# A change to a kernel

A Trainium2 kernel in raw Bass. Each change is traced through the code before it is run; then its result is given, and at the end why.

## The inputs

From the reference program:

~~~python
kernel_name = 'mk_early_fusion_d1_tok_img768_r4_9bf861'
~~~

The reference program's inputs, by name, type and shape:

~~~text
x: float32 [64, 3, 224, 224]
txt: float32 [64, 128, 192]
L0_tok_ln_w: float32 [768]
L0_tok_ln_b: float32 [768]
L0_tok_W: float32 [768, 192]
L0_tok_b: float32 [192]
L0_tok_pos_emd: float32 [1, 196, 192]
L0_attn_A_log: float32 [192, 16]
L0_attn_W_bc: float32 [32, 192]
L0_attn_b_bc: float32 [32]
L0_attn_W_1: float32 [1, 192]
L0_attn_b_1: float32 [1]
L0_attn_W_d: float32 [192, 1]
L0_attn_b_d: float32 [192]
L0_ffn_Wg: float32 [128, 192]
L0_ffn_e_bias: float32 [128]
L0_ffn_W_gate_up: float32 [128, 192, 928]
L0_ffn_W_down: float32 [128, 464, 192]
L0_ffn_Wsg: float32 [192, 928]
L0_ffn_Wsu: float32 [192, 928]
L0_ffn_Wsd: float32 [928, 192]
~~~

## The kernel

This version passes the check below. Parts that the changes do not touch are left out, as marked.

~~~python
from contextlib import ExitStack
import concourse.bass as bass
from concourse import mybir
F32 = mybir.dt.float32
BF16 = mybir.dt.bfloat16
U32 = mybir.dt.uint32
ALU = mybir.AluOpType
ACT = mybir.ActivationFunctionType
AX = mybir.AxisListType
B, L, D, N = 64, 324, 192, 16
IMG, TXT = 196, 128
PATCH, PC = 768, 6
ROWS = (98, 98, 128)
OFF = (0, 98, 196)
PAIRS = B // 2
T_ALL = B * L
LO, HI = 128, D - 128
E, CAP, TOPK = 128, 192, 6
HID, HC = 464, 116
NF = HID // HC
SHID = 928
NJ = SHID // HC
HALF = CAP // 2
# ... lines 24 to 29 stand in the diff
        self.v, self.p, self.h = v, p, h
    @classmethod
    def fixed(cls, n):
        return cls(n, n % 2, n // 2)
    def plus(self, k):
        return Turn(self.v + k, (self.p + k) % 2, self.h + (self.p + k) // 2)
def wait(eng, sem, value):
    if not (isinstance(value, int) and value <= 0):
        eng.wait_ge(sem, value)
def schedule(engine):
    at = []
    def put(piece, lag, k, **steps):
# ... lines 42 to 65 stand in the diff
    put("ln1_stats", -1, 0, dve=12.4, act=13.4)
    put("ln1_apply", -1, 0, dve=14.4, act=15.4)
    for k in range(2):
# ... lines 69 to 82 stand in the diff
    for k in range(2 * NJ):
        for n, piece in enumerate(("up_g", "up_u")):
            step = 6.6 + 0.8 * (2 * (k // 2 * 2 + n) + k % 2)
            put(piece, 2, k, pe=step, act=step + 0.6, dve=step + 0.8)
# ... lines 87 to 93 stand in the diff
    return [x for x in SCHEDULE[engine] if (PAIRS - 1 if x[0] in ("find_a", "find") else 0) <= i - x[1] < PAIRS]
def bank_uses(i):
    return [sum(BANK.get(kind) == bank for kind, _, _ in pieces("pe", i)) for bank in (WORK, SUMS)]
def use_number(i, before):
    def use(piece, k, ago=0):
        bank = BANK[piece]
        same = [(x[0], x[2]) for x in pieces("pe", i - ago) if BANK.get(x[0]) == bank]
        return before[bank] - (len(same) if ago else 0) + same.index((piece, k)) + 1
    return use
def run_bodies(eng, engine, body):
    before = [0, 0]
# ... lines 105 to 107 left out
        before = add(bank_uses(i), 1)
# ... lines 109 to 114 left out
    before = add(steady, LOOP_TO - LOOP_FROM)
    for i in range(LOOP_TO, LAST_BODY + 1):
        body(Turn.fixed(i), pieces(engine, i), use_number(i, before))
        before = add(bank_uses(i), 1)
# ... lines 119 to 129 stand in the diff
    def __init__(self, nc, ctx, ident, found):
        sb = lambda name, shape, dt=F32: ctx.enter_context(nc.sbuf_tensor(name, shape, dt))
        self.ident, (self.base, self.row) = ident, found
        self.slot = sb("slot", [E, CAP])
        self.lane = sb("lane", [E, 1])
        self.block_of = sb("block_of", [E, 2, CAP])
        self.ident_bf = sb("ident_bf", [128, 128], BF16)
        self.ones = sb("ones", [128, 128])
        self.zeros = sb("zeros", [128, XW])
        self.w_tok = sb("w_tok", [128, PC, D + 2])
        self.pos = sb("pos", [ROWS[0], 2, D])
        self.a_neg = sb("a_neg", [128, 2, N])
        self.wbc = sb("wbc", [128, 3, 96])
# ... lines 143 to 150 stand in the diff
        self.ws_u = sb("ws_u", [128, 3, SHID])
        self.ws_d = sb("ws_d", [HC, NJ, D])
        two = lambda name, shape, dt=F32, n=2: [sb(f"{name}{p}", shape, dt) for p in range(n)]
        self.x_in = sb("x_in", [128, 2, PC, IMG])
        self.x_sq = sb("x_sq", [128, PC, IMG])
        self.emb = sb("emb", [ROWS[0], 2, 2, 196])
        self.h = two("h", [128, 2, 3, D])
        self.h2 = two("h2_", [128, 2, 3, D])
        self.xn = sb("xn", [128, 2, 3, LO])
        self.xm = two("xm", [128, 3, 2, HI])
        self.x2 = sb("x2", [128, 2, 3, XW])
        self.moments = two("moments", [128, 6, 6])
        self.mean_var = two("mean_var", [128, 6, 2])
        self.xf = sb("xf", [128, 3, L])
        self.x2f = two("x2f", [128, 3, L])
        self.delta = two("delta", [128, 3, L])
# ... lines 167 to 175 stand in the diff
        self.th = sb("th", [HC, 2, L])
        self.ag = sb("ag", [HC, 2, L])
        self.inter = sb("inter", [HC, NJ, 2, L])
        self.gt = sb("gt", [128, 6, E])
# ... lines 180 to 182 left out
        self.stat = sb("stat", [128, 3, 6, 6])
        self.cnt = sb("cnt", [E, 2 * L])
        self.run = sb("run", [E, 1])
        self.ps = ctx.enter_context(nc.psum_tensor("ps", [128, 8, 512], F32))
def prepare(nc, ctx, a, out, dram_x, b):
    sem = lambda name: ctx.enter_context(nc.semaphore(name))
    counted, filled, made, loaded, prepared = sem("counted"), sem("filled"), sem("made"), sem("loaded"), sem("prepared")
    mean_full, bias_full, a_exp, padded = sem("mean_full"), sem("bias_full"), sem("a_exp"), sem("padded")
    with ExitStack() as tmp:
        sb = lambda name, shape, dt=F32: tmp.enter_context(nc.sbuf_tensor(name, shape, dt))
        w_raw = b.x_in[:].rearrange("p b c t -> p (b c t)")[:, 0:PC * D].rearrange("p (c d) -> p c d", c=PC)
        small = b.x_sq[:].rearrange("p c t -> p (c t)")
        ln_w, ln_b = small[:, 0:PC], small[:, PC:2 * PC]
        b1 = small[:, 14:15]
# ... lines 197 to 205 stand in the diff
            (b1, a["b_1"].broadcast_to([128, 1])),
            (b.wd[:, 0:1], a["w_d"][0:LO]), (b.bd[:, 0:1], a["b_d"][0:LO]),
            (b.e_bias[:], a["e_bias"].broadcast_to([128, E])), (b.ws_d[:], a["ws_d"]),
            (b.wg[:, 0, :], a["wg_t"][0:LO]), (b.ws_g[:, 0, :], a["ws_g"][0:LO]), (b.ws_u[:, 0, :], a["ws_u"][0:LO]),
        ]
        for half in range(2):
            at = slice(HI * half, HI * half + HI)
# ... lines 213 to 218 left out
            col = slice(64 + 16 * half, 65 + 16 * half)
            loads += [(b.wbc[:, half, col], a["w_1"][0:LO]), (b.wbc[at, 2, col], a["w_1"][LO:D])]
            for c in range(2):
                col = slice(32 * c + 16 * half, 32 * c + 16 * half + 16)
# ... lines 223 to 227 left out
        with nc.Block() as block:
            @block.gpsimd
            def _(pool):
                nc.gpsimd.iota(slot_int, [[1, CAP]], base=0, channel_multiplier=0).then_inc(counted, 1)
                nc.gpsimd.iota(lane_int, [[0, 1]], base=0, channel_multiplier=B).then_inc(counted, 1)
                pool.wait_ge(filled, len(zero_tiles))
# ... lines 234 to 245 stand in the diff
                for to, source in loads[0::2]:
                    sp.dma_start(to, source).then_inc(loaded, 16)
                for k in range(2):
                    rows = slice(T_ALL + HALF * k, T_ALL + HALF * k + HALF)
                    sp.dma_start(dram_x[rows], b.zeros[0:HALF, 0:XW]).then_inc(padded, 16)
                    sp.dma_start(out[rows], b.zeros[0:HALF, 0:D]).then_inc(padded, 16)
                sp.wait_ge(padded, 64)
            @block.vector
            def _(dve):
                done = [0]
                def step(ins):
                    done[0] += 1
                    ins.then_inc(prepared, 1)
                    dve.wait_ge(prepared, done[0])
# ... lines 260 to 270 left out
                for c in range(PC):
                    step(nc.vector.tensor_scalar(b.xf[:].rearrange("p a b -> p (a b)")[:, 128 * c:128 * c + 128],
                                                 b.ones[:], ln_b[:, c:c + 1], None, ALU.mult))
                dve.wait_ge(mean_full, 1)
                step(nc.vector.tensor_tensor(b.w_tok[:, :, 0:D], b.w_tok[:, :, 0:D],
                                             b.ps[:, 0, 0:D].unsqueeze(1).broadcast_to([128, PC, D]), ALU.subtract))
                dve.wait_ge(bias_full, 1)
# ... lines 278 to 289 stand in the diff
            def _(act):
                act.wait_ge(filled, len(zero_tiles))
                for to, source in loads[1::2]:
                    act.dma_start(to, source).then_inc(loaded, 16)
                act.wait_ge(loaded, 16 * len(loads))
                nc.scalar.activation(b.a_neg[:], b.a_neg[:], ACT.Exp).then_inc(a_exp, 1)
            @block.tensor
            def _(pe):
                pe.wait_ge(prepared, 3 + PC)
                for c in range(PC):
                    mm = nc.tensor.matmul(b.ps[:, 0, 0:D], mean_w, b.w_tok[:, c, 0:D], start=(c == 0), stop=(c == PC - 1))
                mm.then_inc(mean_full, 1)
                pe.wait_ge(prepared, 3 + 2 * PC)
                for c in range(PC):
# ... lines 304 to 316 stand in the diff
    txt_loaded = [sem(f"txt_loaded{p}") for p in range(2)]
    work_full, work_free = sem("work_full"), sem("work_free")
    sums_full, sums_free = sem("sums_full"), sem("sums_free")
    emb_var, emb_log, emb_r0, emb_done = sem("emb_var"), sem("emb_log"), sem("emb_r0"), sem("emb_done")
    ln_var = [sem(f"ln{k}_var") for k in (1, 2)]
    ln_log = [sem(f"ln{k}_log") for k in (1, 2)]
# ... lines 323 to 333 stand in the diff
    g_full, th_ready, g_used = sem("g_full"), sem("th_ready"), sem("g_used")
    u_full, inter_ready, out_ready = sem("u_full"), sem("inter_ready"), sem("out_ready")
# ... lines 336 to 342 stand in the diff
            self.eng, self.sem, self.base, self.n = eng, chains[name], LINKS[name] * t.v, start
        def __call__(self, ins, alone=False):
            self.n += 1
            ins.then_inc(self.sem, 1)
            self.eng.wait_ge(self.sem, self.base + self.n)
            if alone:
# ... lines 349 to 361 stand in the diff
                        wait(sp, resid_done, t.v - 1)
                        sp.dma_start(b.h[t.p][:, :, 2, :], a["txt"][bass.ds(t.v * 2, 2)].rearrange("b r d -> r b d")).then_inc(txt_loaded[t.p], 16)
                    elif kind == "store_out":
                        sp.wait_ge(sums_free, use("down", k))
                        sp.dma_start(token_rows(out, t, k), b.h2[t.p][0:ROWS[k], :, k, :]).then_inc(out_stored[t.p][k], 16)
                    elif kind == "store_mid":
                        sp.wait_ge(factor_ready, t.v + 1)
                        for c in range(3):
                            sp.dma_start(token_rows(dram_x, t, c), b.x2[0:ROWS[c], :, c, :]).then_inc(rows_stored, 16)
                        sp.wait_ge(cnt_ready, t.v + 1)
# ... lines 372 to 374 left out
            for p in range(2):
                for k in range(3):
                    sp.wait_ge(out_stored[p][k], 16 * PAIRS // 2)
            sp.wait_ge(rows_stored, 48 * PAIRS)
            sp.wait_ge(cnt_stored, 16 * PAIRS)
        @block.gpsimd
        def _(pool):
            def body(i, todo, use):
                for kind, lag, n in todo:
                    t = i.plus(-lag)
# ... lines 385 to 391 stand in the diff
                        pool.wait_ge(c_used, N * t.v + n + 1)
                        y = b.y[t.p][:]
                        if n == 1:
                            wait(pool, resid_done, t.v - 1)
                            nc.gpsimd.tensor_tensor(y, b.state[0][:], b.state[1][:], ALU.add).then_inc(y_added, 1)
                        else:
                            pool.wait_ge(y_added, 15 * t.v + n - 1)
                            nc.gpsimd.tensor_tensor(y, y, b.state[n % 4][:], ALU.add).then_inc(y_added, 1)
            run_bodies(pool, "pool", body)
        @block.scalar
        def _(act):
            def rsqrt_guess(m, rows, cols, var_sem, log_sem, out_sem, t):
                act.wait_ge(var_sem, t.v + 1)
                nc.scalar.activation(stat[0:rows, m, 5, 0:cols], stat[0:rows, m, 4, 0:cols], ACT.Ln).then_inc(log_sem, 1)
                act.wait_ge(log_sem, t.v + 1)
                nc.scalar.activation(stat[0:rows, m, 5, 0:cols], stat[0:rows, m, 5, 0:cols], ACT.Exp, scale=-0.5).then_inc(out_sem, 1)
            def body(i, todo, use):
                for kind, lag, k in todo:
                    t = i.plus(-lag)
# ... lines 411 to 424 stand in the diff
                        nc.scalar.activation(b.x_sq[:], b.x_in[:, k], ACT.Square).then_inc(sq_ready, 1)
                    elif kind == "emb":
                        act.wait_ge(sums_full, use(kind, k))
                        if k == 0:
                            wait(act, emb_done, t.v)
                        nc.scalar.activation(b.emb[:, k].rearrange("p a b -> p (a b)"), sums[0:ROWS[0], 0:392], ACT.Copy).then_inc(sums_free, 1)
# ... lines 431 to 435 left out
                    elif kind in ("ln1_apply", "ln2_apply"):
                        m = int(kind[2]) - 1
                        act.wait_ge(ln_scale[m], t.v + 1)
                        if m == 0:
                            wait(act, du_ready, t.v)
                            source, to, width = b.h[t.p], b.xn, LO
                        else:
                            wait(act, cnt_ready, t.v)
                            wait(act, rows_stored, 48 * t.v)
                            source, to, width = b.h2[t.p], b.x2, D
                        for q in range(2):
                            for c in range(3):
                                at = 3 * q + c
                                norm = {"scale": stat[:, m + 1, 3, at:at + 1], "bias": stat[:, m + 1, 2, at:at + 1]}
                                nc.scalar.activation(b.xm[m][:, c, q, :], source[:, q, c, LO:D], ACT.Identity, **norm)
                                last = nc.scalar.activation(to[:, q, c, 0:width], source[:, q, c, 0:width], ACT.Identity, **norm)
                        last.then_inc(ln_done[m], 1)
                    elif kind == "x1_turn":
                        act.wait_ge(work_full, use(kind, k))
                        if k == 0:
                            wait(act, du_ready, t.v)
                        nc.scalar.activation(b.xf[:, k, :], work[:, 0:L], ACT.Copy).then_inc(work_free, 1)
                    elif kind == "x2_turn":
                        act.wait_ge(work_full, use(kind, k))
                        if k == 0:
                            wait(act, u_full, 2 * NJ * (t.v - 1))
# ... lines 462 to 482 stand in the diff
                    elif kind == "gate":
                        act.wait_ge(work_full, use(kind, k))
                        if k == 0:
                            wait(act, factor_ready, t.v)
                        nc.scalar.activation(b.gt[0:98, 3 * k:3 * k + 2, :], work[0:98, 0:256].rearrange("p (k e) -> p k e", k=2), ACT.Tanh, scale=0.5)
                        nc.scalar.activation(b.gt[:, 3 * k + 2, :], work[:, 256:384], ACT.Tanh, scale=0.5).then_inc(work_free, 1)
                    elif kind == "up_g":
                        act.wait_ge(g_full, 2 * NJ * t.v + k + 1)
                        wait(act, g_used, 2 * NJ * t.v + k - 1)
                        nc.scalar.activation(b.th[:, k % 2], gu_ps[:, k % 2], ACT.Tanh, scale=0.5).then_inc(th_ready, 1)
            run_bodies(act, "act", body)
        @block.vector
        def _(dve):
            def newton(m, rows, cols, link):
                s = stat[0:rows, m, :, 0:cols]
                link(nc.vector.tensor_tensor(s[:, 0, :], s[:, 5, :], s[:, 5, :], ALU.mult))
                link(nc.vector.scalar_tensor_tensor(s[:, 1, :], s[:, 0, :], -0.5, s[:, 4, :], ALU.mult, ALU.mult))
                link(nc.vector.scalar_tensor_tensor(s[:, 3, :], s[:, 1, :], 1.5, s[:, 5, :], ALU.add, ALU.mult))
                return s[:, 3, :]
            def body(i, todo, use):
                for kind, lag, k in todo:
                    t = i.plus(-lag)
# ... lines 505 to 518 stand in the diff
                        ins = nc.vector.tensor_tensor(to[0:r, :, k, :], to[0:r, :, k, :], sums[0:r, 0:2 * D].rearrange("p (b d) -> p b d", b=2), ALU.add)
                        ins.then_inc(sums_free, 1)
                        if k == 2:
                            dve.wait_ge(sums_free, use(kind, k))
                            nc.vector.memset(stat[0:1, 0, 2, 4:5], 0.0).then_inc(out_ready, 1)
                    elif kind == "resid":
                        dve.wait_ge(work_full, use(kind, k))
# ... lines 526 to 529 left out
                        nc.vector.tensor_tensor(b.h2[t.p][0:r, :, k, LO:D], b.h[t.p][0:r, :, k, LO:D],
                                                work[0:r, 2 * LO:2 * LO + 2 * HI].rearrange("p (b d) -> p b d", b=2), ALU.add).then_inc(work_free, 1)
                        if k == 2:
                            dve.wait_ge(work_free, use(kind, k))
                            nc.vector.memset(stat[0:1, 0, 2, 5:6], 0.0).then_inc(resid_done, 1)
                    elif kind == "emb_stats":
                        dve.wait_ge(sums_free, use("emb", 1))
                        link = Chain(dve, "emb", t)
                        col = lambda c: b.emb[:, :, :, c:c + 1].rearrange("p b k c -> p (b k) c")[:, :, 0]
# ... lines 539 to 543 left out
                    elif kind == "emb_scale":
                        dve.wait_ge(emb_r0, t.v + 1)
                        wait(dve, resid_done, t.v - 1)
                        link = Chain(dve, "emb", t, 3)
                        r = newton(0, ROWS[0], 4, link).rearrange("p (b k) -> p b k", b=2).unsqueeze(3).broadcast_to([ROWS[0], 2, 2, D])
                        to = b.h[t.p][0:ROWS[0], :, 0:2, :]
                        link(nc.vector.tensor_tensor(to, b.emb[:, :, :, 0:D], r, ALU.mult))
                        nc.vector.tensor_tensor(to, to, b.pos[:].unsqueeze(1).broadcast_to([ROWS[0], 2, 2, D]), ALU.add).then_inc(emb_done, 1)
                    elif kind in ("ln1_stats", "ln2_stats"):
# ... lines 553 to 561 left out
                        link = Chain(dve, kind[:3], t)
# ... lines 563 to 565 left out
                        for at in range(6):
                            ins = nc.vector.bn_aggr(b.mean_var[m][:, at, :], b.moments[m][:, at, :])
                        link(ins)
                        nc.vector.tensor_scalar(stat[:, m + 1, 4, :], b.mean_var[m][:, :, 1], EPS, None, ALU.add).then_inc(ln_var[m], 1)
                    elif kind in ("ln1_apply", "ln2_apply"):
                        m = int(kind[2]) - 1
                        dve.wait_ge(ln_r0[m], t.v + 1)
# ... lines 573 to 596 stand in the diff
                            dve.wait_ge(work_free, use("gate", 1, 1))
                            link(nc.vector.tensor_scalar(b.gt[:], b.gt[:], 0.5, 0.5, ALU.mult, ALU.add))
                            link(nc.vector.tensor_tensor(b.ch[:], b.gt[:], b.e_bias[:].unsqueeze(1).broadcast_to([128, 6, E]), ALU.add), alone=True)
                        elif k == 1:
                            for c in range(6):
                                ins = nc.vector.max(b.top8[:, c, :], b.ch[:, c, :])
                            link(ins)
# ... lines 604 to 610 left out
                    elif kind == "weigh":
                        link = Chain(dve, "weigh", t, (0, 1)[k])
# ... lines 613 to 621 left out
                    elif kind == "count":
# ... lines 623 to 628 left out
                        for q in range(2):
                            if q == 1:
                                dve.wait_ge(block_step, t.v + 1)
                            ins = nc.vector.scalar_tensor_tensor(b.block_of[:, 0, :], b.slot[:], b.cnt[:, L * q + L - 1:L * q + L], b.block_of[:, 0, :], ALU.is_ge, ALU.add)
                            ins.then_inc((block_step, cnt_ready)[q], 1)
                    elif kind == "find_a":
# ... lines 635 to 637 left out
                        nc.vector.tensor_scalar(b.block_of[:, 1, :], b.block_of[:, 0, :], b.lane[:, 0:1], None, ALU.add).then_inc(find_ready, 1)
                    elif kind == "find":
                        dve.wait_ge(work_full, use(kind, k))
                        nc.vector.tensor_scalar(b.base[:], work[0:HALF, 0:2 * E].rearrange("p (q e) -> p q e", q=2), float(L), None, ALU.mult)
                        nc.vector.tensor_copy(b.row[:], work[0:HALF, 2 * E:4 * E].rearrange("p (q e) -> p q e", q=2)).then_inc(work_free, 1)
                    elif kind == "up_g":
                        dve.wait_ge(th_ready, 2 * NJ * t.v + k + 1)
                        wait(dve, inter_ready, 2 * NJ * t.v + k - 1)
                        nc.vector.scalar_tensor_tensor(b.ag[:, k % 2], b.th[:, k % 2], 1.0, gu_ps[:, k % 2], ALU.add, ALU.mult).then_inc(g_used, 1)
                    elif kind == "up_u":
# ... lines 648 to 651 left out
                        nc.vector.tensor_tensor(b.inter[:, k // 2, k % 2], b.ag[:, k % 2], gu_ps[:, k % 2], ALU.mult).then_inc(inter_ready, 1)
            run_bodies(dve, "dve", body)
        @block.tensor
        def _(pe):
            def up(weights, t, k):
# ... lines 657 to 670 stand in the diff
                    if BANK.get(kind) == WORK:
# ... lines 672 to 686 stand in the diff
                            mm = nc.tensor.matmul(sums[0:ROWS[k], D * q:D * q + D], b.inter[:, j, q, OFF[k]:OFF[k] + ROWS[k]], b.ws_d[:, j, :],
                                                  start=(j == 0), stop=(j == NJ - 1))
                        if q == 1:
                            mm.then_inc(sums_full, 1)
                    elif kind == "resid":
                        pe.wait_ge(y_added, 15 * (t.v + 1))
                        for q in range(3):
                            mm = nc.tensor.transpose(work[0:ROWS[k], 128 * q:128 * q + 128], b.y[t.p][:, q, OFF[k]:OFF[k] + ROWS[k]], b.ident[:])
                        mm.then_inc(work_full, 1)
                    elif kind in ("x1_turn", "x2_turn"):
# ... lines 697 to 699 left out
                        for c in range(3):
                            r = ROWS[c]
                            source = x[0:r, k, c, 0:LO] if k < 2 else b.xm[m][0:r, c].rearrange("p b d -> p (b d)")
                            mm = nc.tensor.transpose(work[:, OFF[c]:OFF[c] + r], source, b.ident[0:r, 0:r])
                        mm.then_inc(work_full, 1)
                    elif kind == "gate":
                        for c in range(3):
                            to, at = work[0:ROWS[c], E * c:E * c + E], slice(OFF[c], OFF[c] + ROWS[c])
                            nc.tensor.matmul(to, b.x2f[t.p][:, k, at], b.wg[:, 0, :], start=True, stop=False)
                            mm = nc.tensor.matmul(to, b.x2f[t.p][:, 2, at], b.wg[:, 1 + k, :], start=False, stop=True)
                        mm.then_inc(work_full, 1)
                    elif kind == "count":
                        pe.wait_ge(mask_ready, t.v + 1)
                        turned = work.bitcast(BF16)
                        for q in range(2):
                            for c in range(3):
                                r = ROWS[c]
                                mm = nc.tensor.transpose(turned[:, L * q + OFF[c]:L * q + OFF[c] + r], b.mask[0:r, 3 * q + c, :], b.ident_bf[0:r, 0:r])
                        mm.then_inc(work_full, 1)
                    elif kind == "find":
                        pe.wait_ge(find_ready, 2)
                        for c in range(2):
                            for q in range(2):
                                mm = nc.tensor.transpose(work[0:HALF, (2 * c + q) * E:(2 * c + q + 1) * E], b.block_of[:, c, HALF * q:HALF * q + HALF], b.ident[:])
                        mm.then_inc(work_full, 1)
                    elif kind in ("emb_a", "emb"):
                        pe.wait_ge(sq_ready, 2 * t.v + k + 1)
                        c = 0 if kind == "emb_a" else 1
                        at = slice(98 * c, 98 * c + 98)
                        for f in range(PC):
                            mm = nc.tensor.matmul(sums[0:98, 196 * c + D + 2:196 * c + D + 4], b.x_sq[:, f, at], b.ones[:, 0:2], start=(f == 0), stop=(f == PC - 1))
                        if c == 1:
                            mm.then_inc(sq_used, 1)
                        for f in range(PC):
                            mm = nc.tensor.matmul(sums[0:98, 196 * c:196 * c + D + 2], b.x_in[:, k, f, at], b.w_tok[:, f, :], start=(f == 0), stop=(f == PC - 1))
                        if c == 1:
                            mm.then_inc(sums_full, 1)
# ... lines 737 to 748 stand in the diff
                        up(b.ws_g, t, k).then_inc(g_full, 1)
                    elif kind == "up_u":
                        pe.wait_ge(g_used, 2 * NJ * t.v + k + 1)
                        up(b.ws_u, t, k).then_inc(u_full, 1)
            run_bodies(pe, "pe", body)
EXPERT_ORDER = [
    ("load_up", -1), ("token", -2), ("row", -3), ("up_g", 0), ("turn", -1), ("down", 1), ("load_down", -1),
# ... lines 756 to 769 left out
def phase2(nc, ctx, a, out, dram_x, dram_cnt, ident, found):
    sb = lambda name, shape, dt=F32: ctx.enter_context(nc.sbuf_tensor(name, shape, dt))
    sem = lambda name: ctx.enter_context(nc.semaphore(name))
    KC = D // 2
    base, row = found
    slot_int = sb("slot_int", [HALF, 2], U32)
    tokens = sb("tokens", [HALF, 2, E])
    two = lambda name, shape, dt=F32: [sb(f"{name}{p}", shape, dt) for p in range(2)]
# ... lines 778 to 791 left out
    ps = ctx.enter_context(nc.psum_tensor("e_ps", [128, 8, 512], F32))
# ... lines 793 to 812 left out
    with nc.Block() as block:
# ... lines 814 to 916 left out
        def _(pe):
            def apply(to_bank, t, first):
                for f in range(NF):
                    for c in range(2):
                        mm = nc.tensor.matmul(ps[0:HC, to_bank + f // 2, CAP * (f % 2):CAP * (f % 2) + CAP],
                                              w_up[t.p][:, c, first + HC * f:first + HC * f + HC], xgt[t.p][:, c, :], start=(c == 0), stop=(c == 1))
                return mm
            def body(i, todo):
                for kind, lag in todo:
                    t = i.plus(-lag)
                    if kind == "turn":
                        pe.wait_ge(x_gathered[t.p], 32 * t.h + 32)
                        wait(pe, xgt_ready, t.v)
                        for c in range(2):
                            for q in range(2):
                                mm = nc.tensor.transpose(ps[0:KC, 5, CAP * c + HALF * q:CAP * c + HALF * q + HALF], xg[t.p][:, q, KC * c:KC * c + KC], ident[0:HALF, 0:HALF])
                        mm.then_inc(turn_full, 1)
                    elif kind == "gate":
# ... lines 935 to 937 left out
                        for q in range(2):
                            for c in range(2):
                                mm = nc.tensor.matmul(ps[0:HALF, 6, q:q + 1], xgt[t.p][:, c, HALF * q:HALF * q + HALF], w_up[t.p][:, c, 2 * HID:2 * HID + 1], start=(c == 0), stop=(c == 1))
# ... lines 941 to 947 left out
                    elif kind == "down":
# ... lines 949 to 951 left out
                        for q in range(2):
                            for f in range(NF):
                                at = CAP * (f % 2) + HALF * q
                                mm = nc.tensor.matmul(ps[0:HALF, 4, D * q:D * q + D], inter[:, f // 2, at:at + HALF], w_down[t.p][:, f, :], start=(f == 0), stop=(f == NF - 1))
# ... lines 956 to 998 left out
~~~

## The check

Each version is built for the chip and then run in the instruction-level simulator with its race detector on. The run must end, and the outputs must be finite and agree with the reference within bounds. A version can fail by a data race, a semaphore race, a deadlock, NaN or inf, wrong values, a read of memory that it has not written, or a refusal by the build. The simulator fills memory that was never written with NaN and refuses most reads of bytes that still belong to an earlier tile.

## Change 1, to the kernel above

~~~diff
--- before.py
+++ after.py
@@ -24,6 +24,7 @@
 SCALE = 2.5
 EPS = 1e-5
 BIG = 3.0e38
+RESTART, SLOWEST = 1.0e30, 1.0e-20
 XW = D + 2
 class Turn:
     def __init__(self, v, p, h):
@@ -42,24 +43,27 @@
         if engine in steps:
             at.append((steps[engine], len(at), (piece, lag, k)))
     for n in range(N):
-        b, lag = 2 * (n - 2) + 1, 0
+        b, lag = 2 * n - 4, 0
         if b < 0:
             b, lag = b + 32, -1
-        put("fill_b", lag, n, pe=b, act=b + 1, pool=b + 2)
+        put("fill_b", lag, n, sp=b, pool=b + 3)
+        c, lag = 2 * n - 2.3, 0
+        if c < 0:
+            c, lag = c + 32, -1
+        put("load_c", lag, n, sp=c)
         d, lag = (2 * n - 1.5, 0) if n else (30.5, -1)
         put("decay", lag, n, act=d + 0.3)
         put("scan", 0, n, dve=2 * n)
-        put("fill_c", 0, n, pe=2 * n, dve=2 * n + 1.2, pool=2 * n + 2)
+        put("fill_c", 0, n, dve=2 * n + 1.2, pool=2 * n + 2)
     for k in range(3):
         put("down_a", 3, k, pe=0.1 + 2 * k)
         put("down", 3, k, pe=1.1 + 2 * k, dve=2.1 + 2 * k)
-        put("store_out", 3, k, sp=2.6 + 2 * k)
+        put("store_out", 3, k, sp=3.6 + 2 * k)
         put("resid", 1, k, pe=4.9 + 1.8 * k, dve=5.7 + 1.8 * k)
         put("x2_turn", 1, k, pe=15.2 + 1.1 * k, act=16.2 + 1.1 * k)
         put("x1_turn", -1, k, pe=18.2 + 1.1 * k, act=19.2 + 1.1 * k)
-        put("step_size", -1, k, pe=25.2 + k, act=26.2 + k)
     put("load_x", -2, 0, sp=1.5)
-    put("load_txt", -1, 0, sp=14)
+    put("load_txt", -1, 0, sp=10.2)
     put("ln2_stats", 1, 0, dve=10.3, act=11.3)
     put("ln2_apply", 1, 0, dve=12.3, act=13)
     put("emb_scale", -1, 0, dve=11.1)
@@ -69,14 +73,17 @@
         put("gate", 1, k, pe=22.1 + k, act=23.3 + k)
         put("emb_a", -2, k, pe=8.5 + 6 * k, act=7.5 + 5.2 * k)
         put("emb", -2, k, pe=9.5 + 5.85 * k, act=13.2 + 5.85 * k)
-    put("bc_values", -1, 0, pe=21.5, act=22.3, dve=23.4)
+    put("bc_values", -1, 0, pe=21.5, act=22.3, sp=22.9)
+    put("load_s", -1, 0, sp=24.1)
+    for k in range(2):
+        put("step_size", -1, k, act=26.2 + k)
     put("softplus", -1, 0, act=28.5, dve=29.2)
     for k in range(3):
         put("choose", 2, k, dve=1.3 + k)
     put("weigh", 2, 0, dve=5)
     put("weigh", 2, 1, dve=6)
     put("count", 2, 0, pe=3.2, dve=5.2)
-    put("store_mid", 2, 0, sp=5.5)
+    put("store_mid", 2, 0, sp=6.5)
     put("find_a", 2, 0, dve=7.5)
     put("find", 2, 0, pe=7.6, dve=8.6)
     put("emb_stats", -2, 0, dve=20.4, act=21.4)
@@ -87,7 +94,7 @@
     return [piece for _, _, piece in sorted(at)]
 SCHEDULE = {engine: schedule(engine) for engine in ("pe", "act", "dve", "pool", "sp")}
 WORK, SUMS = 0, 1
-BANK = {"resid": WORK, "x2_turn": WORK, "gate": WORK, "count": WORK, "x1_turn": WORK, "bc_values": WORK, "step_size": WORK, "find": WORK,
+BANK = {"resid": WORK, "x2_turn": WORK, "gate": WORK, "count": WORK, "x1_turn": WORK, "bc_values": WORK, "find": WORK,
         "down": SUMS, "emb": SUMS}
 FIRST_BODY, LOOP_FROM, LOOP_TO, LAST_BODY = -2, 3, 29, PAIRS + 2
 def pieces(engine, i):
@@ -119,11 +126,12 @@
 def build(nc, a, out):
     dram_x = nc.dram_tensor("token_rows", (T_ALL + CAP, XW), F32).ap()
     dram_cnt = nc.dram_tensor("running_counts", (E * B, L), F32).ap()
+    dram_bc = nc.dram_tensor("bc_rows", (2 * 2 * N, 9 * L), F32).ap()
     with ExitStack() as outer:
         ident = outer.enter_context(nc.sbuf_tensor("ident", [128, 128], F32))
         found = tuple(outer.enter_context(nc.sbuf_tensor(name, [HALF, 2, E], F32)) for name in ("base", "row"))
         with ExitStack() as ctx:
-            phase1(nc, ctx, a, out, dram_x, dram_cnt, ident, found)
+            phase1(nc, ctx, a, out, dram_x, dram_cnt, dram_bc, ident, found)
         with ExitStack() as ctx:
             phase2(nc, ctx, a, out, dram_x, dram_cnt, ident, found)
 class Buffers:
@@ -143,8 +151,6 @@
         self.bc_bias = sb("bc_bias", [32, 2])
         self.wd = sb("wd", [128, 2])
         self.bd = sb("bd", [128, 2])
-        self.pick = sb("pick", [96, 32], BF16)
-        self.pick2 = sb("pick2", [96, N, 128], BF16)
         self.wg = sb("wg", [128, 3, E])
         self.e_bias = sb("e_bias", [128, E])
         self.ws_g = sb("ws_g", [128, 3, SHID])
@@ -167,9 +173,7 @@
         self.du = two("du", [128, 3, L])
         self.soft = sb("soft", [128, 3, L])
         self.bcv = sb("bcv", [32, 3, L])[:]
-        self.mid_part = sb("mid_part", [32, 3, L], BF16)
-        self.parts = two("parts", [96, 3, L], BF16)
-        self.decay = two("decay", [128, 3, L])
+        self.c_wide = two("c_wide", [128, 3, L])
         self.b_wide = two("b_wide", [128, 3, L])
         self.state = two("state", [128, 3, L], n=4)
         self.y = two("y", [128, 3, L])
@@ -197,9 +201,8 @@
         b_tok = b.emb[0:ROWS[0], 0, 0, 0:D]
         mean_w = b.soft[:, 0, 0:128]
         slot_int, lane_int = small[:, 200:200 + CAP].bitcast(U32), small[:, 400:401].bitcast(U32)
-        zero_tiles = [b.ident[:], b.ident_bf[:], b.pick[:], b.wbc[:], b.wg[:, 1:3], b.ws_g[:, 1:3], b.ws_u[:, 1:3], b.zeros[:],
-                      b.gt[:], b.x2[:, :, :, D:XW], b.run[:], b.stat[:], b.block_of[:], *(t[:, :, 0:2, :] for t in (*b.h, *b.h2)),
-                      *(t[:, :, 0:1] for t in b.decay)]
+        zero_tiles = [b.ident[:], b.ident_bf[:], b.wbc[:], b.wg[:, 1:3], b.ws_g[:, 1:3], b.ws_u[:, 1:3], b.zeros[:],
+                      b.gt[:], b.x2[:, :, :, D:XW], b.run[:], b.stat[:], b.block_of[:], *(t[:, :, 0:2, :] for t in (*b.h, *b.h2))]
         loads = [
             (w_raw, a["w_tok"]), (ln_w, a["ln_w"]), (ln_b, a["ln_b"]), (b_tok, a["b_tok"].broadcast_to([ROWS[0], D])),
             (b.pos[:], a["pos"]), (b.a_neg[:, 0, :], a["a_log"][0:LO]),
@@ -234,12 +237,7 @@
                 for tile in (b.ident, b.ident_bf):
                     nc.gpsimd.affine_select(out=tile[:], in_=tile[:], compare_op=ALU.not_equal, fill=1.0, base=0,
                                             pattern=[[-1, 128]], channel_multiplier=1).then_inc(made, 1)
-                for part in range(3):
-                    pool.wait_ge(made, 2 + part)
-                    rows = b.pick[32 * part:32 * part + 32, :]
-                    nc.gpsimd.affine_select(out=rows, in_=rows, compare_op=ALU.not_equal, fill=1.0, base=0,
-                                            pattern=[[-1, 32]], channel_multiplier=1).then_inc(made, 1)
-                pool.wait_ge(made, 5)
+                pool.wait_ge(made, 2)
             @block.sync
             def _(sp):
                 sp.wait_ge(filled, len(zero_tiles))
@@ -278,12 +276,8 @@
                 for k in range(2):
                     step(nc.vector.tensor_tensor(b.pos[:, k, :], b.pos[:, k, :], b.ps[0:ROWS[0], 1, 0:D], ALU.add))
                     step(nc.vector.tensor_tensor(b.pos[:, k, :], b.pos[:, k, :], b_tok, ALU.add))
-                dve.wait_ge(made, 5)
-                for half in range(2):
-                    step(nc.vector.tensor_copy(b.pick2[:, :, HI * half:HI * half + HI],
-                                               b.pick[:, N * half:N * half + N].unsqueeze(2).broadcast_to([96, N, HI])))
                 dve.wait_ge(a_exp, 1)
-                step(nc.vector.tensor_scalar(b.a_neg[:], b.a_neg[:], -1.0, None, ALU.mult))
+                step(nc.vector.tensor_scalar(b.a_neg[:], b.a_neg[:], -1.0, -SLOWEST, ALU.mult, ALU.min))
                 step(nc.vector.scalar_tensor_tensor(b.bd[:], b.wd[:], b1, b.bd[:], ALU.mult, ALU.add))
                 step(nc.vector.tensor_scalar(b.ws_d[:], b.ws_d[:], 0.5, None, ALU.mult))
             @block.scalar
@@ -304,13 +298,13 @@
                     wide = b.xf[:].rearrange("p a b -> p (a b)")[:, 128 * c:128 * c + ROWS[0]]
                     mm = nc.tensor.matmul(b.ps[0:ROWS[0], 1, 0:D], wide, w_raw[:, c, :], start=(c == 0), stop=(c == PC - 1))
                 mm.then_inc(bias_full, 1)
-def phase1(nc, ctx, a, out, dram_x, dram_cnt, ident, found):
+def phase1(nc, ctx, a, out, dram_x, dram_cnt, dram_bc, ident, found):
     b = Buffers(nc, ctx, ident, found)
     prepare(nc, ctx, a, out, dram_x, b)
     sem = lambda name: ctx.enter_context(nc.semaphore(name))
     ps, stat = b.ps, b.stat
     flat = ps[:].rearrange("p b c -> p (b c)")
-    b_bank, c_bank = 0, 2 * 512
+    state_ps = [flat[:, 1024 * r:1024 * r + 3 * L] for r in range(2)]
     gu_ps = ps[0:HC, 4:6, 0:L]
     work, sums = ps[:, 6, :], ps[:, 7, :]
     x_loaded, sq_ready, sq_used = sem("x_loaded"), sem("sq_ready"), sem("sq_used")
@@ -323,11 +317,12 @@
     ln_r0 = [sem(f"ln{k}_r0") for k in (1, 2)]
     ln_scale = [sem(f"ln{k}_scale") for k in (1, 2)]
     ln_done = [sem(f"ln{k}_done") for k in (1, 2)]
-    parts_ready = sem("parts_ready")
-    soft_abs, soft_exp, soft_ready, du_ready = sem("soft_abs"), sem("soft_exp"), sem("soft_ready"), sem("du_ready")
+    bc_ready, bc_stored, s_loaded = sem("bc_ready"), sem("bc_stored"), sem("s_loaded")
+    b_loaded = [sem(f"b_loaded{p}") for p in range(2)]
+    c_loaded = [sem(f"c_loaded{p}") for p in range(2)]
+    soft_relu, soft_abs, soft_exp, soft_ready, du_ready = sem("soft_relu"), sem("soft_abs"), sem("soft_exp"), sem("soft_ready"), sem("du_ready")
     decay_ready, scan_done = sem("decay_ready"), sem("scan_done")
-    b_full, b_copied, input_ready = sem("b_full"), sem("b_copied"), sem("input_ready")
-    c_full, c_used, y_added = sem("c_full"), sem("c_used"), sem("y_added")
+    input_ready, c_used, y_added = sem("input_ready"), sem("c_used"), sem("y_added")
     resid_done = sem("resid_done")
     mask_ready, factor_ready, cnt_ready = sem("mask_ready"), sem("factor_ready"), sem("cnt_ready")
     block_step, find_ready = sem("block_step"), sem("find_ready")
@@ -336,7 +331,7 @@
     out_stored = [[sem(f"out_stored{p}{k}") for k in range(3)] for p in range(2)]
     rows_stored, cnt_stored = sem("rows_stored"), sem("cnt_stored")
     waited = sem("waited")
-    LINKS = {"emb": 7, "ln1": 5, "ln2": 5, "bc": 4, "soft": 1, "choose": 5, "weigh": 4}
+    LINKS = {"emb": 7, "ln1": 5, "ln2": 5, "soft": 2, "choose": 5, "weigh": 4}
     chains = {k: sem(f"chain_{k}") for k in LINKS}
     class Chain:
         def __init__(self, eng, name, t, start=0):
@@ -349,13 +344,44 @@
                 self.eng.sem_inc(waited, 1)
     def token_rows(dram, t, k):
         return dram[bass.ds(t.v * (2 * L), 2 * L)].rearrange("(b r) d -> r b d", b=2)[OFF[k]:OFF[k] + ROWS[k]]
+    def bc_rows(t, half, first, rows):
+        at = (2 * t.p + half) * N + first
+        return dram_bc[at:at + rows]
     with nc.Block() as block:
         @block.sync
         def _(sp):
             def body(i, todo, use):
                 for kind, lag, k in todo:
                     t = i.plus(-lag)
-                    if kind == "load_x":
+                    if kind == "fill_b":
+                        if k == 0:
+                            sp.wait_ge(bc_stored, 96 * t.v + 96)
+                        wait(sp, input_ready, N * t.v + k - 1)
+                        for half in range(2):
+                            sp.dma_start(b.b_wide[k % 2][HI * half:HI * half + HI].rearrange("p a t -> p (a t)"),
+                                         bc_rows(t, half, k, 1)[:, 0:3 * L].broadcast_to([HI, 3 * L])).then_inc(b_loaded[k % 2], 16)
+                    elif kind == "load_c":
+                        wait(sp, c_used, N * t.v + k - 1)
+                        for half in range(2):
+                            sp.dma_start(b.c_wide[k % 2][HI * half:HI * half + HI].rearrange("p a t -> p (a t)"),
+                                         bc_rows(t, half, k, 1)[:, 3 * L:6 * L].broadcast_to([HI, 3 * L])).then_inc(c_loaded[k % 2], 16)
+                    elif kind == "bc_values":
+                        sp.wait_ge(bc_ready, t.v + 1)
+                        wait(sp, c_used, N * (t.v - 1))
+                        for image in range(2):
+                            rows = b.bcv[N * image:N * image + N]
+                            for half in range(2):
+                                to = bc_rows(t, half, 0, N).rearrange("n (c q t) -> n c q t", c=3, q=3)
+                                sp.dma_start(to[:, :, image, :], rows).then_inc(bc_stored, 16)
+                                if half == image:
+                                    sp.dma_start(to[:, :, 2, :], rows).then_inc(bc_stored, 16)
+                    elif kind == "load_s":
+                        sp.wait_ge(bc_stored, 96 * t.v + 96)
+                        wait(sp, du_ready, t.v)
+                        for half in range(2):
+                            sp.dma_start(b.soft[HI * half:HI * half + HI].rearrange("p a t -> p (a t)"),
+                                         bc_rows(t, half, 0, 1)[:, 6 * L:9 * L].broadcast_to([HI, 3 * L])).then_inc(s_loaded, 16)
+                    elif kind == "load_x":
                         wait(sp, emb_var, t.v)
                         sp.dma_start(b.x_in[:], a["x"][bass.ds(t.v * 2, 2)].rearrange("b p c t -> p b c t")).then_inc(x_loaded, 16)
                     elif kind == "load_txt":
@@ -385,7 +411,7 @@
                     if kind == "fill_b":
                         if n == 0:
                             pool.wait_ge(du_ready, t.v + 1)
-                        pool.wait_ge(b_copied, N * t.v + n + 1)
+                        pool.wait_ge(b_loaded[n % 2], 32 * (N // 2 * t.v + n // 2 + 1))
                         wait(pool, y_added, 15 * t.v + (max(n - 4, 1) if n >= 4 else n - 3))
                         nc.gpsimd.tensor_tensor(b.state[n % 4][:], b.du[t.p][:], b.b_wide[n % 2][:], ALU.mult).then_inc(input_ready, 1)
                     elif kind == "fill_c" and n > 0:
@@ -411,14 +437,10 @@
                     if kind == "decay":
                         if k == 0:
                             act.wait_ge(du_ready, t.v + 1)
-                        wait(act, scan_done, N * t.v + k - 1)
-                        to = b.decay[k % 2]
-                        nc.scalar.activation(to[:, 0:2, 1:L], b.delta[t.p][:, 0:2, 1:L], ACT.Exp, scale=b.a_neg[:, 0, k:k + 1])
-                        nc.scalar.activation(to[:, 2, 1:L], b.delta[t.p][:, 2, 1:L], ACT.Exp, scale=b.a_neg[:, 1, k:k + 1]).then_inc(decay_ready, 1)
-                    elif kind == "fill_b":
-                        act.wait_ge(b_full, N * t.v + k + 1)
-                        wait(act, input_ready, N * t.v + k - 1)
-                        nc.scalar.activation(b.b_wide[k % 2][:].rearrange("p a t -> p (a t)"), flat[:, b_bank:b_bank + 3 * L], ACT.Copy).then_inc(b_copied, 1)
+                        wait(act, c_used, N * t.v + k - 1)
+                        to = state_ps[k % 2]
+                        nc.scalar.activation(to[:, 0:2 * L], b.delta[t.p][:, 0:2, :].rearrange("p a t -> p (a t)"), ACT.Exp, scale=b.a_neg[:, 0, k:k + 1])
+                        nc.scalar.activation(to[:, 2 * L:3 * L], b.delta[t.p][:, 2, :], ACT.Exp, scale=b.a_neg[:, 1, k:k + 1]).then_inc(decay_ready, 1)
                     elif kind == "emb_a":
                         act.wait_ge(x_loaded, 16 * t.v + 16)
                         wait(act, sq_used, 2 * t.v + k)
@@ -462,21 +484,23 @@
                         nc.scalar.activation(b.x2f[t.p][:, k, :], work[:, 0:L], ACT.Copy).then_inc(work_free, 1)
                     elif kind == "bc_values":
                         act.wait_ge(work_full, use(kind, k))
-                        wait(act, parts_ready, t.v)
+                        wait(act, bc_stored, 96 * t.v)
                         nc.scalar.activation(b.bcv[:, 0, :], work[0:32, 0:L], ACT.Identity, bias=b.bc_bias[:, 0:1])
                         nc.scalar.activation(b.bcv[:, 1, :], work[32:64, 0:L], ACT.Identity, bias=b.bc_bias[:, 1:2])
                         nc.scalar.activation(b.bcv[:, 2, :], work[64:96, 0:L], ACT.Copy).then_inc(work_free, 1)
+                        act.wait_ge(work_free, use(kind, k))
+                        act.sem_inc(bc_ready, 1)
                     elif kind == "step_size":
-                        col = 1 if k == 2 else 0
-                        act.wait_ge(work_full, use(kind, k))
                         if k == 0:
-                            wait(act, du_ready, t.v)
+                            act.wait_ge(s_loaded, 32 * t.v + 32)
                             wait(act, decay_ready, N * (t.v - 1))
-                        scale, bias = b.wd[:, col:col + 1], b.bd[:, col:col + 1]
-                        nc.scalar.activation(b.soft[:, k, :], work[:, 0:L], ACT.Abs, scale=scale, bias=bias).then_inc(soft_abs, 1)
-                        nc.scalar.activation(b.delta[t.p][:, k, :], work[:, 0:L], ACT.Relu, scale=scale, bias=bias).then_inc(work_free, 1)
+                        part = slice(0, 2) if k == 0 else slice(2, 3)
+                        scale, bias = b.wd[:, k:k + 1], b.bd[:, k:k + 1]
+                        nc.scalar.activation(b.delta[t.p][:, part, :], b.soft[:, part, :], ACT.Relu, scale=scale, bias=bias).then_inc(soft_relu, 1)
+                        act.wait_ge(soft_relu, 2 * t.v + k + 1)
+                        nc.scalar.activation(b.soft[:, part, :], b.soft[:, part, :], ACT.Abs, scale=scale, bias=bias).then_inc(soft_abs, 1)
                     elif kind == "softplus":
-                        act.wait_ge(soft_abs, 3 * t.v + 3)
+                        act.wait_ge(soft_abs, 2 * t.v + 2)
                         nc.scalar.activation(b.soft[:], b.soft[:], ACT.Exp, scale=-1.0).then_inc(soft_exp, 1)
                         act.wait_ge(soft_exp, t.v + 1)
                         nc.scalar.activation(b.soft[:], b.soft[:], ACT.Ln, bias=1.0).then_inc(soft_ready, 1)
@@ -505,14 +529,14 @@
                     if kind == "scan":
                         dve.wait_ge(decay_ready, N * t.v + k + 1)
                         dve.wait_ge(input_ready, N * t.v + k + 1)
-                        s = b.state[k % 4][:].rearrange("p a t -> p (a t)")
-                        nc.vector.tensor_tensor_scan(s, b.decay[k % 2][:].rearrange("p a t -> p (a t)"), s, 0.0,
+                        s = state_ps[k % 2]
+                        nc.vector.tensor_tensor_scan(s, s, b.state[k % 4][:].rearrange("p a t -> p (a t)"), 0.0,
                                                      ALU.mult, ALU.add).then_inc(scan_done, 1)
                     elif kind == "fill_c":
-                        dve.wait_ge(c_full, N * t.v + k + 1)
+                        dve.wait_ge(c_loaded[k % 2], 32 * (N // 2 * t.v + k // 2 + 1))
                         dve.wait_ge(scan_done, N * t.v + k + 1)
-                        s = b.state[k % 4][:].rearrange("p a t -> p (a t)")
-                        nc.vector.tensor_tensor(s, s, flat[:, c_bank:c_bank + 3 * L], ALU.mult).then_inc(c_used, 1)
+                        nc.vector.tensor_tensor(b.state[k % 4][:].rearrange("p a t -> p (a t)"), state_ps[k % 2],
+                                                b.c_wide[k % 2][:].rearrange("p a t -> p (a t)"), ALU.mult).then_inc(c_used, 1)
                     elif kind == "down":
                         dve.wait_ge(sums_full, use(kind, k))
                         r, to = ROWS[k], b.h2[t.p]
@@ -573,24 +597,13 @@
                         link = Chain(dve, kind[:3], t, 2)
                         r = newton(m + 1, 128, 6, link)
                         nc.vector.scalar_tensor_tensor(stat[:, m + 1, 2, :], b.mean_var[m][:, :, 0], -1.0, r, ALU.mult, ALU.mult).then_inc(ln_scale[m], 1)
-                    elif kind == "bc_values":
-                        dve.wait_ge(work_free, use(kind, k))
-                        wait(dve, c_full, N * (t.v - 1))
-                        p, v = b.parts[t.p], b.bcv
-                        link = Chain(dve, "bc", t)
-                        link(nc.vector.tensor_copy(p[0:32], v))
-                        link(nc.vector.tensor_tensor(v, v, p[0:32], ALU.subtract))
-                        link(nc.vector.tensor_copy(b.mid_part[:], v))
-                        nc.vector.tensor_copy(p[32:64], b.mid_part[:])
-                        link(nc.vector.tensor_tensor(v, v, b.mid_part[:], ALU.subtract))
-                        nc.vector.tensor_copy(p[64:96], v).then_inc(parts_ready, 1)
                     elif kind == "softplus":
                         dve.wait_ge(soft_ready, t.v + 1)
-                        dve.wait_ge(work_free, use("step_size", 2))
                         wait(dve, input_ready, N * (t.v - 1))
                         link = Chain(dve, "soft", t)
                         link(nc.vector.tensor_tensor(b.delta[t.p][:], b.delta[t.p][:], b.soft[:], ALU.add))
-                        nc.vector.tensor_tensor(b.du[t.p][:], b.delta[t.p][:], b.xf[:], ALU.mult).then_inc(du_ready, 1)
+                        link(nc.vector.tensor_tensor(b.du[t.p][:], b.delta[t.p][:], b.xf[:], ALU.mult))
+                        nc.vector.memset(b.delta[t.p][:, :, 0:1], RESTART).then_inc(du_ready, 1)
                     elif kind == "choose":
                         link = Chain(dve, "choose", t, (0, 2, 4)[k])
                         if k == 0:
@@ -657,14 +670,6 @@
                 q, to, cols = k % 2, gu_ps[:, k % 2, :], slice(HC * (k // 2), HC * (k // 2) + HC)
                 nc.tensor.matmul(to, weights[:, 0, cols], b.x2f[t.p][:, q, :], start=True, stop=False)
                 return nc.tensor.matmul(to, weights[:, 1 + q, cols], b.x2f[t.p][:, 2, :], start=False, stop=True)
-            def spread(t, n, c, bank):
-                rhs, edge = b.parts[t.p][:, c, :], 512 - L
-                row = lambda q: b.pick[:, 16 * q + n:16 * q + n + 1].broadcast_to([96, 128])
-                to = lambda first, last: flat[:, bank + first:bank + last]
-                nc.tensor.matmul(to(0, L), row(0), rhs, start=True, stop=True)
-                nc.tensor.matmul(to(L, 512), row(1), rhs[:, 0:edge], start=True, stop=True)
-                nc.tensor.matmul(to(512, 2 * L), row(1), rhs[:, edge:L], start=True, stop=True)
-                return nc.tensor.matmul(to(2 * L, 3 * L), b.pick2[:, n, :], rhs, start=True, stop=True)
             def body(i, todo, use):
                 for kind, lag, k in todo:
                     t = i.plus(-lag)
@@ -672,15 +677,7 @@
                         wait(pe, work_free, use(kind, k) - 1)
                     elif kind in ("down_a", "emb_a"):
                         wait(pe, sums_free, use(kind[:-2], k) - 1)
-                    if kind == "fill_b":
-                        if k == 0:
-                            pe.wait_ge(parts_ready, t.v + 1)
-                        wait(pe, b_copied, N * t.v + k)
-                        spread(t, k, 0, b_bank).then_inc(b_full, 1)
-                    elif kind == "fill_c":
-                        wait(pe, c_used, N * t.v + k)
-                        spread(t, k, 1, c_bank).then_inc(c_full, 1)
-                    elif kind in ("down_a", "down"):
+                    if kind in ("down_a", "down"):
                         pe.wait_ge(inter_ready, 2 * NJ * (t.v + 1))
                         q = 0 if kind == "down_a" else 1
                         for j in range(NJ):
@@ -737,12 +734,6 @@
                     elif kind == "bc_values":
                         for q in range(3):
                             mm = nc.tensor.matmul(work[0:96, 0:L], b.wbc[:, q, :], b.xf[:, q, :], start=(q == 0), stop=(q == 2))
-                        mm.then_inc(work_full, 1)
-                    elif kind == "step_size":
-                        if k == 0:
-                            pe.wait_ge(parts_ready, t.v + 1)
-                        pick = b.pick[:, 16 * k:16 * k + 1].broadcast_to([96, 128]) if k < 2 else b.pick2[:, 0, :]
-                        mm = nc.tensor.matmul(work[:, 0:L], pick, b.parts[t.p][:, 2, :], start=True, stop=True)
                         mm.then_inc(work_full, 1)
                     elif kind == "up_g":
                         wait(pe, inter_ready, 2 * NJ * t.v + k - 1)
~~~

### Trace

1. The hunks in order:
- Constants `RESTART, SLOWEST`.
- The schedule: `fill_b` goes from PE/ACT/Pool to SP/Pool, `load_c` and `load_s` are new on SP, `fill_c` loses PE, `step_size` becomes ACT only with k 0..1, and `load_txt`, `store_out` and `store_mid` move.
- `BANK` loses `step_size`.
- `dram_bc` is added, [64, 9L].
- Buffers: `pick`, `pick2`, `mid_part`, `parts` and `decay` go; `c_wide` comes.
- Setup: the pick selects and copies go; `a_neg` gets a min.
- `state_ps` takes PSUM banks 0-1 and 2-3.
- Semaphores: `bc_ready`, `bc_stored`, `s_loaded`, `b_loaded`, `c_loaded`, `soft_relu` replace five others.
- SP gets four pieces. Pool waits on `b_loaded`. ACT writes decay to PSUM. DVE scans in PSUM. `softplus` gains a memset. PE loses `spread` and `step_size`.

2. Space. Out go 64+4096+1944+3888+7776 bytes; in come 7776. The total shrinks. PSUM is unchanged: `state_ps` uses columns 0..971 and 1024..1995, `gu_ps` banks 4-5, `work` 6, `sums` 7.

3. DRAM layout. `to[:, :, image, :]` is [16, 3, L], and `rows` is `bcv[16*image ..]`, also [16, 3, L]. With HI = 64, half 0 gets q=0 image 0, q=1 image 1, q=2 image 0; half 1 has q=2 image 1. This is the old mapping of `pick` and `pick2`. B, C and S lie at columns 0, 3L and 6L, matching the three reads. S reads row 0 of each half; q=0 comes from `bcv` row 0 and q=1 from row 16, as before. The highest row is (2+1)*16+15 = 63, in bounds. `t.p` indexes Python lists such as `b.h[t.p]`, so the slice start is a plain integer. Every column of every row is written before the first read.

4. `bc_stored` count. Each image gives two stores plus one for `half == image`: 6 DMAs, 96 per turn, matching `96 * t.v + 96`. The next batch follows `bc_ready`, which follows ACT's `wait(act, bc_stored, 96 * t.v)`, so batches cannot mix. The same wait protects `bcv` from being overwritten while stores read it.

5. Does `load_c`, which has no `bc_stored` wait, read early? SP order for turn t in body t-1: `bc_values` 22.9, `load_s` 24.1, `fill_b` 0 at 28, `load_c` 0 at 29.7. Both `load_s` and `fill_b` 0 block SP on the full 96 first. Closed by `sp.wait_ge(bc_stored, 96 * t.v + 96)`.

6. Reuse of a `dram_bc` parity: stores of turn t wait `c_used >= N*(t-1)`, meaning turns 0..t-2 are finished. Each C product waited on `c_loaded`; each scan waited on `input_ready`, which Pool raised after `b_loaded`; and `decay_ready` followed `s_loaded` on ACT. All three reads are covered.

7. `b_loaded[k % 2]`: two DMAs, 32 per k, 8 values of k per parity, so 256 per turn. Pool at t=0: n=0 waits 32, n=1 waits 32 on the other semaphore, n=14 waits 256. At t=1, n=0: 288. SP's load k waits `input_ready >= 16t+k-1`, so product k-2 is done, and so is its wait on the semaphore. No increment of a later load can satisfy an earlier wait. `c_loaded` has the same shape with `c_used`. The Trainium skill's DMA page asks for a semaphore per in-flight slot; the two halves sharing one are always waited for together.

8. Decay in PSUM. ACT k writes `state_ps[k % 2]` after `c_used >= 16t+k-1`: k=2 needs two products, so product 0, the last reader of banks 0-1, is done. At k=0 of turn t the value is 16t-1, product 14 of the previous turn; at k=1 product 15. While DVE works on one pair of banks, ACT writes the other, so the bank collision the Trainium skill's PSUM page describes does not arise. PE no longer touches banks 0-3; setup's matmuls there lie in an earlier Block.

9. Operand rules. The scan has in0 in PSUM, in1 in SBUF and output over in0; `fill_c` has one PSUM and one SBUF input. The PSUM page allows one PSUM tensor input and fp32 writes. An output over two banks is limited by that page for matmuls only; for a DVE or ACT write the Trainium skill does not say, which leaves a small doubt.

10. out = decay*state + input is the same formula with its operands in order. Restart: column 0 of each L block of `delta` holds 1e30, and `a_neg <= -1e-20`, so the exponent is at most -1e10 and Exp gives 0. With a rate near 16 the product is -1.6e31, finite. Does `du` see 1e30? The `du` multiply is linked and waited for before the memset. `LINKS["soft"]` = 2 equals the two links.

11. `state[n % 4]`: the scan now only reads it; `fill_c` writes after `scan_done`, and Pool adds after `c_used`. Pool's refill waits for add n-4: n=5 waits 15t+1, the add that reads slot 1. Fits.

12. `step_size`: Relu reads `soft` into `delta`, ACT waits `soft_relu` 2t+k+1, then Abs in place; `softplus` waits 2t+2. `load_s` waits `du_ready >= t`, after DVE's last read of `soft`. `delta[t.p]` is overwritten after `decay_ready >= 16(t-1)`, after turn t-2's last read, and in full, so column 0 loses 1e30. The removed DVE wait on `step_size` is replaced by `soft_ready`, which follows both Relus on ACT.

13. `bc_ready`: ACT waits for its own `work_free` count, then increments. Only the third activation carries the increment; the earlier two precede it on ACT, a strict FIFO per the TensorE page, whose wording concerns the queue. The old DVE reader of `bcv` rested on the same increment; the detector's treatment of that is not contradicted by a line here.

14. Removed PE waits (`parts_ready`, `b_copied`, `c_used`): remaining PE reads carry their own waits, `y_added` for `y`, `inter_ready` for `inter`, and `work_free` use-1 for `xf` in `bc_values`. In setup, `made` drops to 2 with two selects left, and `filled` follows `len(zero_tiles)`. PE's `prepared` thresholds precede the removed steps.

15. Deadlock on SP's in-order queue? Positions: `fill_b` n at 2n-4 needs Pool n-2 at 2n-5; `load_c` n at 2n-2.3 needs DVE n-2 at 2n-2.8; decay n at 2n-1.2 needs the same; `bc_values` 22.9 needs ACT 22.3; `step_size` 26.2 needs SP 24.1; `load_txt` 10.2 needs `resid` at 9.3; `store_out` 3.6+2k needs 2.1+2k; `store_mid` 6.5 follows `weigh` 1 at 6. Wrap: `load_c` 1 at 31.7 needs product 15 at 31.2; Pool `fill_b` 0 at 31 needs `softplus` at 29.2. Each of these waits points backward, so a cycle is unlikely. `bank_uses` counts PE pieces, and `step_size` left both PE and `BANK`.

16. Forecast: no fault found. The riskiest new access is ACT's decay write into banks DVE has just used, closed by `wait(act, c_used, N * t.v + k - 1)`. Remaining doubt: two-bank writes and the `bc_ready` hand-off. A pass is expected.

Verdict before the run: it passes the check (chance of passing: 82 in 100).

### Result

The version passed the check.

## Why change 1 passed

A near version deadlocked:

~~~text
DeadlockException: Deadlock detected!
simulate(): machine quiescent with 16 timeline(s) still parked — deadlock:
  Core 0: DVE waits for SP, SP waits for DVE.
  The program has branches, so an instruction said to be still to come may never run.
  Core 0: DVE is stuck at I-4249 (EventSemaphore, just before kernel.py:588): txt_loaded1 (Sem113) is 0 and must be >= 16. SP I-293 (DMACopy, kernel.py:389) would add 16, but comes 4 instructions after I-288, where SP is stuck; 3 more instructions would add to it.
  Core 0: SP is stuck at I-288 (DMACopy, kern
~~~

From that version to this one:

~~~diff
--- before.py
+++ after.py
@@ -64,5 +64,5 @@
         put("x1_turn", -1, k, pe=18.2 + 1.1 * k, act=19.2 + 1.1 * k)
     put("load_x", -2, 0, sp=1.5)
-    put("load_txt", -1, 0, sp=14)
+    put("load_txt", -1, 0, sp=10.2)
     put("ln2_stats", 1, 0, dve=10.3, act=11.3)
     put("ln2_apply", 1, 0, dve=12.3, act=13)
~~~

The place that could most easily have broken is the order on the sync queue, which now carries the scan's loads. `load_txt` for turn t runs in body t-1 and feeds `ln1_stats` on DVE at 12.4.

In the near version it stood at `sp=14`, behind `load_c` 8 at 13.7. That load waits `c_used` >= 16t'+7 (t' the turn being scanned), so it needs product 6. Product 6 is DVE's `fill_c` 6 at 13.2, behind `ln1_stats`. So DVE waits for text while SP waits for DVE.

The message names DVE stuck on `txt_loaded1` at 0, needing 16, and SP stuck at I-288, before I-293 which would add it. That I-288 belongs to `load_c` 8 is likely. Parity 1 at 0 fits turn 1, the first loaded while another turn is scanned.

`put("load_txt", -1, 0, sp=10.2)` breaks the cycle. The last scan loads ahead of it are `load_c` 6 at 9.7, needing product 4 at 9.2, and `fill_b` 7 at 10, needing Pool's product 5 at 9. Its own wait on `resid_done` is met at 9.3, before 12.4.

Before the change, 14 was safe because SP had no scan loads. The rule comes from the code and the message: a queue blocked at one wait issues nothing behind it.

The trace in hindsight. The forecast was right. Step 15 decided it, but only half closed the risk: "`load_txt` 10.2 needs `resid` at 9.3" checks what the load needs, not that `ln1_stats` at 12.4 needs the load. That DVE wait stands in left-out lines; the message shows it.

Step 8 is false in "k=2 needs two products": 16t+1 asks for one product of this turn, product 0; its conclusion stands.

Step 13 rested partly on a guess about the detector. Step 9 is wrong that nothing is stated on two-bank writes outside matmuls: the SBUF page records float32 writes by VectorE and ScalarE that continue into the next PSUM bank, measured on trn2. The pass settles, for the checker, the two-bank writes and the `bc_ready` hand-off; this kernel was not run on a chip.

To carry over. When blocking loads are added to an in-order DMA queue, check each older load on that queue for its consumer too: no wait ahead of the load may need work that the consumer's engine issues after waiting for it.
